# Deepening the input-tile ring from four to eight slots in a two-layer group-norm convolution kernel, with trip counts, statistics prefetch and next-window preparation steps re-timed

A Trainium2 kernel in raw Bass, reviewed for correctness before it was run.

## The reference

~~~python
import numpy as np
import jax
import jax.numpy as jnp
def _softmax(x, axis=-1):
    return jax.nn.softmax(x, axis=axis)
def _gelu(x):
    return jax.nn.gelu(x, approximate=True)
def _silu(x):
    return jax.nn.silu(x)
def _sigmoid(x):
    return jax.nn.sigmoid(x)
def _layernorm(x, axis=-1, eps=1e-5):
    m = jnp.mean(x, axis=axis, keepdims=True)
    v = jnp.var(x, axis=axis, keepdims=True)
    return (x - m) / jnp.sqrt(v + eps)
def _scatter_add(tgt, idx, src, axis=0):
    return tgt.at[idx].add(src)
def _segment_sum(src, seg, n):
    return jax.ops.segment_sum(src, seg, n)
kernel_name = 'mk_conv_preact_d2_conv_nchw8_71512b'
def setup_inputs(seed: int = 0):
    np.random.seed(seed)
    _w = jnp.asarray
    def _rec_inputs():
        import jax
        import jax.numpy as jnp
        _gk = jax.random.key(seed)
        x = -9.629e-05 + 1 * jax.random.normal(jax.random.fold_in(_gk, 1), (8, 8, 1024, 1024), jnp.float32)
        return x
    x = _rec_inputs()
    def _L0_conv_setup():
        import jax, jax.numpy as jnp
        import numpy as np
        import math
        B, C_IN, C_OUT = (32, 8, 8)
        H, W = (1024, 1024)
        KH, KW = (3, 3)
        STRIDE = 1
        PAD = 1
        key = jax.random.key(seed)
        k1, k2, k3 = jax.random.split(key, 3)
        stdv = math.sqrt(1.0 / (C_IN * KH * KW))
        x = jax.random.normal(k1, (B, C_IN, H, W), dtype=jnp.float32)
        weight = jax.random.uniform(k2, (C_OUT, C_IN, KH, KW), dtype=jnp.float32, minval=-stdv, maxval=stdv)
        bias = jax.random.uniform(k3, (C_OUT,), dtype=jnp.float32, minval=-stdv, maxval=stdv)
        return {'input': x, 'weight': weight, 'bias': bias}
    _L0_conv_all = _L0_conv_setup()
    _L0_conv_in = {k: v for k, v in _L0_conv_all.items() if k in ('weight', 'bias', )}
    del _L0_conv_all
    def _L1_conv_setup():
        import jax, jax.numpy as jnp
        import numpy as np
        key = jax.random.key(seed)
        k1, k2, k3 = jax.random.split(key, 3)
        x = jax.random.normal(k1, (16, 8, 1024, 1024), dtype=jnp.float32)
        weight = jax.random.normal(k2, (8, 8, 3, 3), dtype=jnp.float32) * 0.1
        bias = jax.random.normal(k3, (8,), dtype=jnp.float32) * 0.1
        return {'x': x, 'weight': weight, 'bias': bias}
    _L1_conv_all = _L1_conv_setup()
    _L1_conv_in = {k: v for k, v in _L1_conv_all.items() if k in ('weight', 'bias', )}
    del _L1_conv_all
    return {
        "x": x,
        "L0_conv_weight": _L0_conv_in["weight"],
        "L0_conv_bias": _L0_conv_in["bias"],
        "L1_conv_weight": _L1_conv_in["weight"],
        "L1_conv_bias": _L1_conv_in["bias"],
    }
def reference(x, L0_conv_weight, L0_conv_bias, L1_conv_weight, L1_conv_bias):
    import jax
    import jax.numpy as jnp
    def _L0_conv_ref(input, weight, bias):
        import jax, jax.numpy as jnp
        import numpy as np
        import math
        B, C_IN, C_OUT = (32, 8, 8)
        H, W = (1024, 1024)
        KH, KW = (3, 3)
        STRIDE = 1
        PAD = 1
        out = jax.lax.conv_general_dilated(input, weight, window_strides=(STRIDE, STRIDE), padding=[(PAD, PAD), (PAD, PAD)], dimension_numbers=('NCHW', 'OIHW', 'NCHW'))
        return out + bias[None, :, None, None]
    def _L1_conv_ref(x, weight, bias):
        import jax, jax.numpy as jnp
        import numpy as np
        out = jax.lax.conv_general_dilated(x, weight, window_strides=(1, 1), padding=((1, 1), (1, 1)), dimension_numbers=('NCHW', 'OIHW', 'NCHW'))
        return out + bias[None, :, None, None]
    def _gn(v, G=4, eps=1e-5):
        B_, C_, H_, W_ = v.shape
        g = v.reshape(B_, G, C_ // G, H_, W_)
        m = jnp.mean(g, axis=(2, 3, 4), keepdims=True)
        s = jnp.var(g, axis=(2, 3, 4), keepdims=True)
        return ((g - m) / jnp.sqrt(s + eps)).reshape(v.shape)
    def _ln_c(v, eps=1e-6):
        m = jnp.mean(v, axis=1, keepdims=True)
        s = jnp.var(v, axis=1, keepdims=True)
        return (v - m) / jnp.sqrt(s + eps)
    def _ln_t(v, eps=1e-5):
        m = jnp.mean(v, axis=-1, keepdims=True)
        s = jnp.var(v, axis=-1, keepdims=True)
        return (v - m) / jnp.sqrt(s + eps)
    def _to_tokens(v):
        B_, C_, H_, W_ = v.shape
        return v.reshape(B_, C_, H_ * W_).transpose(0, 2, 1)
    def _from_tokens(t, like):
        B_, C_, H_, W_ = like.shape
        return t.transpose(0, 2, 1).reshape(B_, C_, H_, W_)
    x = x + _L0_conv_ref(_gn(x), L0_conv_weight, L0_conv_bias)
    x = x + _L1_conv_ref(_gn(x), L1_conv_weight, L1_conv_bias)
    return x
_drawn_inputs = setup_inputs
def setup_inputs(seed=0):
    import zlib
    import numpy as np
    out = dict(_drawn_inputs(seed))
    spreads = {}
    factors = {}
    for name, (base, spread) in spreads.items():
        noise = np.random.default_rng([zlib.crc32(name.encode()), seed]).standard_normal(out[name].shape)
        drawn = base * np.exp(spread * noise) if base else spread * noise
        out[name] = jnp.asarray(drawn.astype(out[name].dtype))
    for name, factor in factors.items():
        out[name] = (out[name] * factor).astype(out[name].dtype)
    return out
~~~

## The kernel before

This version passed the check below.

Parts that the change does not touch are left out, as marked.

~~~python
from contextlib import ExitStack
import concourse.bass as bass
from concourse import mybir
F32 = mybir.dt.float32
ALU = mybir.AluOpType
ACT = mybir.ActivationFunctionType
AX_X = mybir.AxisListType.X
P = 128
HALF = P // 2
CH = 8
IMAGES = 8
SIDE = 1024
GROUPS = 4
GROUP_CH = CH // GROUPS
GROUP_SIZE = GROUP_CH * SIDE * SIDE
ROWS = P // CH
EPS = 1e-5
BANK = 512
KW = 3
ROWS_IN = 8
ROWS_OUT = 6
BANDS = 2
UNIT_ROWS = BANDS * ROWS_OUT
UNITS = SIDE // UNIT_ROWS
LAST = UNITS
STEPS = UNITS + 1
LAST_ROW = UNITS * UNIT_ROWS
LAST_ROWS = SIDE - LAST_ROW
LAST_MID = LAST_ROWS - 1
LAST_IN = SIDE - ROWS_IN
PAIRS = IMAGES // 2
BOTH = 2 * GROUPS
RING = 4
HEAD = 5
TRIPS = 15
TAIL = HEAD + TRIPS * RING
VALID = 16
OUT_ROWS = BANDS * ROWS_OUT * CH
STAT_ROWS = 256
X_TRIPS = TRIPS + 1
STATS = 2 * CH * SIDE // STAT_ROWS
STAT_SLOTS = 4
STAT_PARTS = STAT_ROWS * SIDE // P // BANK
PER_GROUP = STATS * STAT_PARTS // BOTH
PAIR = 2 * CH
COLS1 = VALID + CH * ROWS_OUT + VALID
INNER, TOP, BOTTOM = range(3)
FIRST, SECOND, LAST_BAND = range(3)
BLOCKS0 = (((8, 0, 1), (16, 1, 2), (32, 5, 2), (48, 3, 2)),
           ((0, 5, 2), (16, 1, 2), (32, 3, 2)),
           ((16, 5, 2), (48, 7, 1)))
PLACES = ((0, 8, 16, 24, 48, 56, 32, 40), (32, 40, 16, 24, 48, 56, 0, 8))
TAKEN_IN = (range(ROWS_IN), range(1, ROWS_IN), range(LAST_ROWS + 1))
MID_PARTS = 80
assert LAST_ROWS == 4 and TAIL <= UNITS - 18
class Window:
    def __init__(self, w, layer, pair, x_pair=None, x_each=0, x_first=0):
        self.w, self.layer, self.pair = w, layer, pair
        self.parity = w % 2
        self.image = 2 * pair
        self.x_pair, self.x_each, self.x_first = x_pair, x_each, x_first
WINDOWS = (Window(0, 0, 0, 1, 4, 0), Window(1, 0, 1, 2, 2, 0), Window(2, 1, 0, 2, 2, STATS // 2),
           Window(3, 0, 2, 3, 2, 0), Window(4, 1, 1, 3, 2, STATS // 2), Window(5, 0, 3),
           Window(6, 1, 2), Window(7, 1, 3))
def same_layer_before(win):
    return sum(v.layer == win.layer for v in WINDOWS[:win.w])
def x_tiles_before(win):
    return STATS + X_TRIPS * sum(v.x_each for v in WINDOWS[:win.w])
def x_uses_before(win, s):
    return STATS // STAT_SLOTS + X_TRIPS * sum(s < v.x_each for v in WINDOWS[:win.w])
def x_slot(win, j):
    if not win.x_each or j % (RING // win.x_each):
        return None
    return j * win.x_each // RING
class Unit:
    def __init__(self, win, b, k=0):
        self.win, self.b, self.k = win, b, k
        self.last = b == LAST
        self.n = k * RING + b
        self.kind = BOTTOM if self.last else TOP if isinstance(self.n, int) and b == 0 else INNER
        self.bank = b % 2
        at = win.w * STEPS + b
        self.slot, self.turn = at % RING, k + at // RING
        self.count = k * RING + at
        self.layer_count = k * RING + (same_layer_before(win) * STEPS + b)
        at = win.w * UNITS + b
        self.out_slot = RING if self.last else at % RING
        self.out_turn = k + at // RING
    def before(self, d):
        at = self.win.w * STEPS + self.b - d
        if at < 0:
            return None
        w, b = divmod(at, STEPS)
        return Unit(WINDOWS[w], b, self.k) if w == self.win.w else Unit(WINDOWS[w], b)
    def after(self, d):
        w, b = divmod(self.win.w * STEPS + self.b + d, STEPS)
        if w == len(WINDOWS):
            return None
        return Unit(WINDOWS[w], b, self.k) if w == self.win.w else Unit(WINDOWS[w], b)
    def out_before(self):
        if self.last:
            return Unit(WINDOWS[self.win.w - 1], LAST) if self.win.w else None
        at = self.win.w * UNITS + self.b - RING
        if at < 0:
            return None
        w, b = divmod(at, UNITS)
        return Unit(WINDOWS[w], b, self.k) if w == self.win.w else Unit(WINDOWS[w], b)
def last_stores(w):
    return sum(2 if v.layer == 0 else LAST_ROWS for v in WINDOWS[:w])
def in_order(engine, win, step):
    for b in range(HEAD):
        step(Unit(win, b), None)
    with engine.Fori(0, TRIPS) as k:
        for j in range(RING):
            step(Unit(win, HEAD + j, k), (j, k))
    for b in range(TAIL, STEPS):
        step(Unit(win, b), None)
def conv_preact_blocks(nc: bass.Bass, x: bass.AP, taps: bass.AP, bias_in: bass.AP,
                       group_sums: bass.AP, out: bass.AP):
    mid = nc.dram_tensor("mid_dram", (IMAGES, SIDE * CH, SIDE), F32).ap()
    x_rows = x.rearrange("n c h w -> (n c h) w")
    with ExitStack() as ctx:
        def sb(name, shape, dt=F32):
            return ctx.enter_context(nc.sbuf_tensor(name, shape, dt))
        def sem(name):
            return ctx.enter_context(nc.semaphore(name))
        x_tile = sb("x_tile", [P, RING, BANDS, SIDE + 2])
        out_tile = sb("out_tile", [P, RING + 1, 2, SIDE])
        stat_tile = sb("stat_tile", [P, STAT_SLOTS, STAT_PARTS * BANK])
        rows0 = sb("rows0", [P, KW + 1, HALF])
        band0 = sb("band0", [P, KW + 1, 3, HALF])
        rows1 = sb("rows1", [P, 3, KW, HALF])
        band1 = sb("band1", [P, 3, KW, COLS1])
        ident1 = sb("ident1", [P, COLS1])
        same_group = sb("same_group", [P, P])
        bias_col = sb("bias_col", [P, 2])
        one = sb("one", [P, HALF])
        own_group = sb("own_group", [P, 2, 2, BOTH])
        mid_group = sb("mid_group", [P, 3, GROUPS])
        average = sb("average", [P, P])
        wts0 = sb("wts0", [P, 2, KW, 3, HALF])
        wts1 = sb("wts1", [P, 2, 2, 3, KW, COLS1])
        bias0 = sb("bias0", [P, 2, 2, 2])
        bias1 = sb("bias1", [P, 2, 3])
        unused = sb("unused", [P, BANK])
        pad = sb("pad", [P, 2, BANDS, 2])
        ones = sb("ones", [P, BANDS, 2])
        bn_x = sb("bn_x", [P, STATS * STAT_PARTS, 6])
        bn_mid = sb("bn_mid", [P, 2, 2, STEPS * 2, 6])
        mv_x = sb("mv_x", [P, BOTH, 2])
        mv_mid = sb("mv_mid", [P, 3, 2, 2])
        share = sb("share", [P, 3, BOTH])
        mean = sb("mean", [P, BOTH])
        shift = sb("shift", [P, 3, BOTH])
        var = sb("var", [P, BOTH])
        root = sb("root", [P, BOTH])
        rstd = sb("rstd", [P, BOTH])
        newton = sb("newton", [P, BOTH])
        picked = sb("picked", [P, 2, 2, BOTH])
        own_mean = sb("own_mean", [P, 2])
        own_rstd = sb("own_rstd", [P, 2])
        taken = sb("taken", [P, 2])
        conv = ctx.enter_context(nc.psum_tensor("conv", [P, 2, 2, SIDE], F32))
        setup_loaded = sem("setup_loaded")
        SETUP = 16 * (3 * ROWS_IN + sum(len(rows) for rows in TAKEN_IN) + 2)
        bands_zeroed = sem("bands_zeroed")
        constants = sem("constants")
        CONSTANTS = 1 + 2 * (1 + ROWS_OUT) + 5 + 4 * 3
        x_loaded = [sem(f"x_loaded{s}") for s in range(RING)]
        stored = [sem(f"stored{s}") for s in range(RING)]
        stored_last = sem("stored_last")
        stat_loaded = [sem(f"stat_loaded{s}") for s in range(STAT_SLOTS)]
        stat_used = sem("stat_used")
        edge_loaded = sem("edge_loaded")
        first_halo, second_halo = sem("first_halo"), sem("second_halo")
        unit_begun, results_seen = sem("unit_begun"), sem("results_seen")
        conv_done = sem("conv_done")
        evicted_a = sem("evicted_a")
        evicted_v = sem("evicted_v")
        mid_taken = sem("mid_taken")
        mean_share, mean_summed, mean_read = sem("mean_share"), sem("mean_summed"), sem("mean_read")
        var_share, var_summed, var_read = sem("var_share"), sem("var_summed"), sem("var_read")
        root_done = sem("root_done")
        pad_known, pads_written = sem("pad_known"), sem("pads_written")
        taken_known, bias_summed = sem("taken_known"), sem("bias_summed")
        wts_ready = sem("wts_ready")
        chain = sem("chain")
        def row_in(unit, band):
            return LAST_IN if unit.last else unit.n * UNIT_ROWS + ROWS_OUT * band
        def halos_through(unit):
            return same_layer_before(unit.win) * UNITS + unit.n
        AGGREGATE, MEAN, VAR, ROOT, WEIGHTS = (TAIL + RING + d for d in (0, 5, 6, 8, 10))
        BIAS = WEIGHTS + 2
        block = ctx.enter_context(nc.Block())
        @block.sync
        def _(sp):
            def load_stat(pair, t, s, used=None):
                if used is not None:
                    sp.wait_ge(stat_used, used)
                sp.dma_start(stat_tile[:, s],
                             x_rows[bass.ds(t * STAT_ROWS + pair * (2 * CH * SIDE), STAT_ROWS), :]
                             .rearrange("(p a) w -> p (a w)", p=P)).then_inc(stat_loaded[s], 16)
            def window(win):
                def step(unit, in_loop):
                    if not in_loop and unit.b == HEAD - 1:
                        for s in range(win.x_each):
                            load_stat(win.x_pair, win.x_first + s, s,
                                      x_tiles_before(win) + s + 1 - win.x_each)
                    if in_loop and x_slot(win, in_loop[0]) is not None:
                        j, k = in_loop
                        s = x_slot(win, j)
                        load_stat(win.x_pair, k * win.x_each + (win.x_first + s + win.x_each), s,
                                  k * win.x_each + (x_tiles_before(win) + s + 1))
                in_order(sp, win, step)
            for s in range(STAT_SLOTS):
                load_stat(0, s, s)
            with sp.Fori(1, STATS // STAT_SLOTS) as k:
                for s in range(STAT_SLOTS):
                    load_stat(0, k * STAT_SLOTS + s, s, k * STAT_SLOTS + (s + 1 - STAT_SLOTS))
            for win in WINDOWS:
                window(win)
            for s in range(RING):
                sp.wait_ge(stored[s], 32 * len(range(s, len(WINDOWS) * UNITS, RING)))
            sp.wait_ge(stored_last, 16 * last_stores(len(WINDOWS)))
        @block.gpsimd
        def _(pool):
            pool.memset(rows0[:, KW, :], 0.0)
            pool.memset(ident1[:, :], 0.0)
            pool.memset(own_group[:, :, :, :], 0.0)
            pool.memset(mid_group[:, :, :], 0.0)
# ... lines 231 to 258 left out
            for region, steps, start, end, first, below in (
# ... lines 260 to 264 left out
                alone(pool.tensor_scalar(part, same_group[start:end, 0:CH:GROUP_CH],
                                         float(ROWS * GROUP_CH * P * steps * SIDE / GROUP_SIZE),
                                         0.0, ALU.mult, ALU.add))
                alone(pool.affine_select(part, part, [[0, GROUPS]], ALU.is_ge, 0.0, -first, 1))
                alone(pool.affine_select(part, part, [[0, GROUPS]], ALU.is_ge, 0.0, below - 1, -1))
            def wait_for_result(unit):
                pool.wait_ge(evicted_a, unit.count + 1)
                pool.sem_inc(results_seen)
                if unit.win.layer == 1:
                    pool.wait_ge(evicted_v, unit.layer_count + 1)
                    pool.sem_inc(results_seen)
            def store(unit):
                win, slot = unit.win, unit.out_slot
                if unit.last and win.layer == 0:
                    both = mid[win.image:win.image + 2].rearrange("n r w -> r n w")
                    first = CH + UNITS * OUT_ROWS
                    for at, part, rows in ((0, PAIR, PAIR), (PAIR, 3 * PAIR, CH)):
                        pool.dma_start(both[first + at:first + at + rows],
                                       out_tile[part:part + rows, slot, :]).then_inc(stored_last, 16)
                    return
                if win.layer == 0:
                    extra = CH if isinstance(unit.n, int) and unit.n == 0 else 0
                    for i in range(2):
                        pool.dma_start(mid[win.image + i, bass.ds(unit.n * OUT_ROWS + (CH - extra),
                                                                  OUT_ROWS + extra), :],
                                       out_tile[VALID - extra:VALID + OUT_ROWS, slot, i]) \
                            .then_inc(stored[slot], 16)
                    return
                pair = out[win.image:win.image + 2].rearrange("n c r w -> (n c) r w")
                if unit.last:
                    for r in range(LAST_ROWS):
                        pool.dma_start(pair[:, LAST_ROW + r, :],
                                       out_tile[VALID + r:VALID + OUT_ROWS:ROWS_OUT, slot, 0]) \
                          .then_inc(stored_last, 16)
                    return
                for band in range(BANDS):
                    row = unit.n * UNIT_ROWS + band * ROWS_OUT
                    pool.dma_start(pair[:, bass.ds(row, ROWS_OUT), :],
                                   out_tile[VALID:VALID + OUT_ROWS, slot, band]) \
                        .then_inc(stored[slot], 16)
            pads = [0]
            def write_pads(unit):
                pads[0] += 1
                earlier = unit.before(RING)
                if earlier is not None:
                    pool.wait_ge(conv_done, earlier.count + 1)
                pool.tensor_copy(x_tile[:, unit.slot, :, 0:SIDE + 2:SIDE + 1],
                                 pad[:, unit.win.parity]).then_inc(pads_written, 1)
            def copy_first_halo(unit):
                earlier = unit.before(1)
                pool.wait_ge(x_loaded[earlier.slot], (earlier.turn + 1) * 32)
                pool.sem_inc(results_seen)
                pool.wait_ge(pads_written, pads[0])
                pool.tensor_copy(x_tile[0:PAIR, unit.slot, :, 1:SIDE + 1],
                                 x_tile[HALF:HALF + PAIR, earlier.slot, :, 1:SIDE + 1]) \
                    .then_inc(first_halo, 1)
            pool.wait_ge(pad_known, 1)
            for b in range(RING):
                write_pads(Unit(WINDOWS[0], b))
            for win in WINDOWS:
                def step(unit, in_loop):
                    wait_for_result(unit)
                    store(unit)
                    following = unit.after(RING)
                    if following is not None and following.b < RING and not in_loop \
                            and following.win is not win:
                        if following.b == 0:
                            pool.wait_ge(pad_known, following.win.w + 1)
                        if win.layer == 1:
                            halo = unit if unit.last else unit.after(1)
                            pool.wait_ge(first_halo, halos_through(halo))
                        write_pads(following)
                    following = unit.after(2)
                    if following is not None and following.win.layer == 1 and following.b:
                        copy_first_halo(following)
                in_order(pool, win, step)
        @block.scalar
        def _(act):
            act.dma_start(bias_col[:, :], bias_in).then_inc(setup_loaded, 16)
            act.dma_start(same_group[:, :], group_sums[:, 0, :]).then_inc(setup_loaded, 16)
            act.wait_ge(bands_zeroed, 1)
            for r in range(ROWS_IN):
# ... lines 347 to 357 left out
            def evict(unit):
                win, slot, bank = unit.win, unit.out_slot, unit.bank
                act.wait_ge(conv_done, unit.count + 1)
                earlier = unit.out_before()
                if earlier is not None:
                    if unit.last:
                        act.wait_ge(stored_last, 16 * last_stores(win.w))
                    else:
                        act.wait_ge(stored[slot], unit.out_turn * 32)
                    if earlier.win.layer == 0:
                        act.wait_ge(mid_taken, earlier.layer_count + 1)
                if win.layer == 0:
                    parts = HALF if unit.last else P
                    for i in range(2):
                        last = act.activation(out_tile[0:parts, slot, i], conv[0:parts, bank, i],
                                              ACT.Identity,
                                              bias=bias0[0:parts, win.parity, int(unit.last),
                                                         i:i + 1])
                else:
                    last = act.activation(out_tile[:, slot, 0], conv[:, bank, 0], ACT.Identity,
                                          bias=bias1[:, win.parity, unit.kind:unit.kind + 1])
                last.then_inc(evicted_a, 1)
            def load(unit):
                win, slot = unit.win, unit.slot
                if win.layer == 0 and not unit.last:
                    for band in range(BANDS):
                        rows = x[win.image:win.image + 2, :, bass.ds(row_in(unit, band), ROWS_IN), :]
                        act.dma_start(x_tile[:, slot, band, 1:SIDE + 1],
                                      rows.rearrange("n c r w -> (n c) r w")) \
                            .then_inc(x_loaded[slot], 16)
                    return
                if win.layer == 0:
                    for i in range(2):
                        act.dma_start(x_tile[HALF * i:HALF * (i + 1), slot, 0, 1:SIDE + 1],
                                      x[win.image + i, :, LAST_IN:SIDE, :]) \
                            .then_inc(x_loaded[slot], 16)
                    return
                def load_rows(part, first, rows, done):
                    both = mid[win.image:win.image + 2, bass.ds(first, rows), :]
                    act.dma_start(x_tile[part:part + rows, slot, :, 1:SIDE + 1],
                                  both.rearrange("n r w -> r n w")).then_inc(done, 16)
                first = unit.n * OUT_ROWS + CH
                if unit.last:
                    load_rows(PAIR, first, PAIR, x_loaded[slot])
                    load_rows(3 * PAIR, first + PAIR, CH, x_loaded[slot])
                    return
                if unit.kind == TOP:
                    load_rows(CH, 0, CH, edge_loaded)
                load_rows(VALID, first, MID_PARTS, x_loaded[slot])
                load_rows(P - PAIR, first + MID_PARTS, PAIR, x_loaded[slot])
            def copy_second_halo(unit):
                act.wait_ge(x_loaded[unit.slot], (unit.turn + 1) * 32)
                act.activation(x_tile[HALF + HALF // 2:HALF + HALF // 2 + PAIR, unit.slot, :,
                                      1:SIDE + 1],
                               x_tile[HALF // 2:HALF // 2 + PAIR, unit.slot, :, 1:SIDE + 1],
                               ACT.Identity).then_inc(second_halo, 1)
            def wait_for_mid(win):
                done = next(v.w for v in WINDOWS if v.layer == 0 and v.pair == win.pair) + 1
                for s in range(RING):
                    act.wait_ge(stored[s], 32 * len(range(s, done * UNITS, RING)))
                act.wait_ge(stored_last, 16 * last_stores(done))
            def take_root(n):
                act.wait_ge(var_read, n + 1)
                act.activation(root[:, :], var[:, :], ACT.Sqrt).then_inc(root_done, 1)
            for b in range(RING):
                load(Unit(WINDOWS[0], b))
            take_root(0)
            for win in WINDOWS:
                act.wait_ge(wts_ready, win.w + 1)
                def step(unit, in_loop):
                    if not in_loop and unit.b == ROOT and win.w + 1 < len(WINDOWS):
                        take_root(win.w + 1)
                    evict(unit)
                    following = unit.after(RING)
                    if following is not None:
                        if following.b == 0 and following.win.layer == 1:
                            wait_for_mid(following.win)
                        neighbour = unit.after(1)
                        if win.layer == 1 and neighbour is not None and neighbour.win is win:
                            act.wait_ge(first_halo, halos_through(neighbour))
                        load(following)
                    following = unit.after(2)
                    if following is not None and following.win.layer == 1 and not following.last:
                        copy_second_halo(following)
                in_order(act, win, step)
        @block.tensor
        def _(pe):
            def mean_sum(n, bank):
                pe.wait_ge(mean_share, n + 1)
                regions = 1 if WINDOWS[n].layer == 0 else 3
                for region in range(regions):
                    last = nc.tensor.matmul(conv[:, bank, 1, BANK:BANK + BOTH], average[:, :],
# ... lines 450 to 452 left out
            def var_sum(n, bank):
                pe.wait_ge(var_share, n + 1)
                regions = 1 if WINDOWS[n].layer == 0 else 3
                for region in range(regions):
                    last = nc.tensor.matmul(conv[:, bank, 1, BANK:BANK + BOTH], average[:, :],
# ... lines 458 to 462 left out
            def bias_sum(n, bank):
                pe.wait_ge(taken_known, n + 1)
                if WINDOWS[n].layer == 0:
                    for kind, band, layout in ((0, 0, FIRST), (0, 1, SECOND), (1, 0, LAST_BAND)):
                        for i in range(2):
# ... lines 468 to 470 left out
                            for kw in range(KW):
                                last = nc.tensor.matmul(to, band0[half, kw, layout],
                                                        taken[half, 0:1], start=(kw == 0),
                                                        stop=(kw == KW - 1))
                else:
                    for kind in range(3):
                        for i in range(2):
# ... lines 478 to 482 left out
                            last = nc.tensor.matmul(to, ident1[0:HALF, own(i)],
                                                    bias_col[0:HALF, 1:2], start=False, stop=True)
                last.then_inc(bias_summed, 1)
            def wait_for_bank(earlier):
                pe.wait_ge(evicted_a, earlier.count + 1)
                if earlier.win.layer == 1:
                    pe.wait_ge(evicted_v, earlier.layer_count + 1)
            def convolve(unit, read=None):
                win, slot, bank = unit.win, unit.slot, unit.bank
                pe.wait_ge(x_loaded[slot], (unit.turn + 1) * 32)
                if win.layer == 1:
                    if unit.kind == TOP:
                        pe.wait_ge(edge_loaded, 16 * (same_layer_before(win) + 1))
                    else:
                        pe.wait_ge(first_halo, halos_through(unit))
                    if not unit.last:
                        pe.wait_ge(second_halo, halos_through(unit) + 1)
                if isinstance(unit.n, int) and unit.n < RING:
                    pe.wait_ge(pads_written, win.w * RING + unit.n + 1)
                pe.sem_inc(unit_begun)
                for c in range(0, SIDE, BANK):
                    if c and read is not None:
                        pe.wait_ge(*read)
                    for kw in range(KW):
                        for half in range(1 if unit.last and win.layer else 2):
                            for middle in range(1 if unit.last and not win.layer else 2):
                                if win.layer == 0:
                                    i, band = half, middle
                                    weights = wts0[HALF * i:HALF * (i + 1), win.parity, kw,
                                                   LAST_BAND if unit.last else band]
                                    to = conv[HALF * band:HALF * (band + 1), bank, i, c:c + BANK]
                                else:
                                    band, i = half, middle
                                    weights = wts1[HALF * band:HALF * (band + 1), win.parity, i,
                                                   INNER if band else unit.kind, kw, own(i)]
                                    to = conv[HALF * i:HALF * (i + 1), bank, band, c:c + BANK]
                                last = nc.tensor.matmul(
                                    to, weights,
                                    x_tile[HALF * half:HALF * (half + 1), slot, middle,
                                           c + kw:c + kw + BANK],
                                    start=(kw == 0), stop=(kw == KW - 1))
                last.then_inc(conv_done, 1)
            pe.wait_ge(setup_loaded, SETUP)
            pe.wait_ge(constants, CONSTANTS)
            mean_sum(0, 0)
            var_sum(0, 1)
            bias_sum(0, 0)
            for win in WINDOWS:
                pe.wait_ge(wts_ready, win.w + 1)
                def step(unit, in_loop):
                    earlier = unit.before(2)
                    if earlier is not None:
                        wait_for_bank(earlier)
                    read = None
                    if not in_loop and win.w + 1 < len(WINDOWS):
                        if unit.b == MEAN:
                            mean_sum(win.w + 1, unit.bank)
                            read = mean_read, win.w + 2
                        if unit.b == VAR:
                            var_sum(win.w + 1, unit.bank)
                            read = var_read, win.w + 2
# ... lines 544 to 546 left out
                    convolve(unit, read)
                in_order(pe, win, step)
        @block.vector
        def _(dve):
# ... lines 551 to 554 left out
            def wait_for_all():
                dve.wait_ge(chain, steps[0])
            def take_x(t, s):
                for q in range(STAT_PARTS):
                    last = dve.bn_stats(
# ... lines 560 to 562 left out
            def take_mid(unit):
                parts = HALF if unit.last else P
                dve.wait_ge(evicted_a, unit.count + 1)
                for i in range(2):
                    for h in range(SIDE // BANK):
                        last = dve.bn_stats(
                            bn_mid[0:parts, unit.win.pair % 2, i, bass.ds(unit.n * 2 + h, 1), :]
# ... lines 570 to 572 left out
            def evict(unit):
# ... lines 574 to 576 left out
                win, slot, bank = unit.win, unit.out_slot, unit.bank
                dve.wait_ge(conv_done, unit.count + 1)
                earlier = unit.out_before()
                if earlier is not None:
                    dve.wait_ge(stored[slot], unit.out_turn * 32)
                    if earlier.win.layer == 0:
                        dve.wait_ge(mid_taken, earlier.layer_count + 1)
                dve.tensor_scalar(out_tile[:, slot, 1], conv[:, bank, 1],
                                  bias1[:, win.parity, INNER:INNER + 1], None, ALU.add) \
# ... lines 586 to 590 left out
            def aggregate_mid(of, region, i):
                first, end = ((0, 2 * UNITS), (2 * UNITS, 2 * STEPS), (0, 2))[region]
                return dve.bn_aggr(mv_mid[:, region, i, :],
                                   bn_mid[:, of.pair % 2, i, first:end, :]
                                   .rearrange("p a b -> p (a b)"))
            def mean_shares(n):
                of = WINDOWS[n]
                wait_for_all()
                if of.layer == 0:
# ... lines 600 to 607 left out
            def var_shares(n, bank):
                of = WINDOWS[n]
                dve.wait_ge(mean_summed, n + 1)
                after_all(dve.tensor_copy(mean[:, :], conv[:, bank, 1, BANK:BANK + BOTH]))
# ... lines 612 to 643 left out
            def make_weights(n):
                win = WINDOWS[n]
                layer, parity = win.layer, win.parity
                dve.wait_ge(root_done, n + 1)
# ... lines 648 to 674 left out
                if layer == 0:
# ... lines 676 to 678 left out
                    dve.tensor_tensor(wts0[:, parity, 1], wts0[:, parity, 1], band0[:, KW], ALU.add)
                else:
                    for i in range(2):
                        last = dve.tensor_scalar(wts1[:, parity, i], band1[:, :, :, :],
# ... lines 683 to 689 left out
            def make_bias(n, bank):
                win = WINDOWS[n]
                dve.wait_ge(bias_summed, n + 1)
                if win.layer == 0:
                    for kind, parts in ((0, P), (1, HALF)):
                        for i in range(2):
                            last = dve.tensor_scalar(bias0[0:parts, win.parity, kind, i:i + 1],
                                                     conv[0:parts, bank, i,
                                                          BANK + kind:BANK + kind + 1],
                                                     bias_col[0:parts, 0:1], None, ALU.add)
                else:
                    last = dve.tensor_copy(bias1[:, win.parity], conv[:, bank, 0, BANK:BANK + 3])
                last.then_inc(wts_ready, 1)
# ... lines 703 to 716 left out
            after_all(last)
            with dve.Fori(0, STATS // STAT_SLOTS) as k:
                for s in range(STAT_SLOTS):
                    dve.wait_ge(stat_loaded[s], (k + 1) * 16)
                    take_x(k * STAT_SLOTS + s, s)
            dve.wait_ge(stat_used, STATS)
            for g in range(BOTH):
                last = aggregate_x(g)
# ... lines 725 to 743 left out
            for win in WINDOWS:
                n = win.w + 1
                following = WINDOWS[n] if n < len(WINDOWS) else None
                def prepare(b):
                    if following is None:
                        return
                    at = b - AGGREGATE
                    if 0 <= at < 4:
                        if at == 0:
                            if following.layer == 0:
                                dve.wait_ge(stat_used, x_tiles_before(following))
                            else:
                                dve.wait_ge(mid_taken, (following.pair + 1) * STEPS)
                        if following.layer == 0:
                            for g in range(2 * at, 2 * at + 2):
                                last = aggregate_x(g)
                        elif at < 2:
                            last = aggregate_mid(following, 0, at)
                        else:
                            aggregate_mid(following, at - 1, 0)
                            last = aggregate_mid(following, at - 1, 1)
                        after_all(last)
                        if at == 3:
                            mean_shares(n)
                    if b == MEAN:
                        var_shares(n, b % 2)
                    if b == VAR:
                        variance(n, b % 2)
                    if b == WEIGHTS:
                        make_weights(n)
                    if b == BIAS:
                        make_bias(n, b % 2)
                def step(unit, in_loop):
                    if not in_loop:
                        prepare(unit.b)
                    j, k = in_loop or (unit.b - TAIL, TRIPS)
                    if 0 <= j < RING and x_slot(win, j) is not None:
                        s = x_slot(win, j)
                        dve.wait_ge(stat_loaded[s], (k + (x_uses_before(win, s) + 1)) * 16)
                        take_x(k * win.x_each + (win.x_first + s), s)
                    if win.layer:
                        evict(unit)
                    else:
                        take_mid(unit)
                in_order(dve, win, step)
def _taps(weight, np):
    return np.transpose(np.asarray(weight)[:, :, ::-1, :], (1, 3, 2, 0)).reshape(CH, KW, -1)
def _group_sums(np):
    channel, row = np.arange(P) % CH, np.arange(P) // CH
    same = (channel[:, None] // GROUP_CH) == (channel[None, :] // GROUP_CH)
    inner = (row >= 1) & (row <= ROWS - 2)
    parts = (same / (ROWS * GROUP_CH), same * inner[:, None] / GROUP_SIZE,
             same * (row == 0)[:, None] / GROUP_SIZE,
             same * (row == ROWS - 1)[:, None] / GROUP_SIZE)
    return np.ascontiguousarray(np.stack(parts, axis=1), dtype=np.float32)
def kernel(x, L0_conv_weight, L0_conv_bias, L1_conv_weight, L1_conv_bias):
    import numpy as np
# ... lines 801 to 803 left out
    arrays = {
# ... lines 805 to 807 left out
        "bias_dram": np.ascontiguousarray(np.tile(biases, (ROWS, 1))),
# ... lines 809 to 811 left out
    args = [nc.dram_tensor(name, a.shape, mybir.dt.from_np(a.dtype), kind="ExternalInput").ap()
            for name, a in arrays.items()]
    out = nc.dram_tensor("out_dram", (IMAGES, CH, SIDE, SIDE), F32, kind="ExternalOutput").ap()
# ... lines 815 to 818 left out
~~~

## The change

The change gives the convolution input its own ring, `X_RING = 8`, so that loads of `x` and of the intermediate run eight units ahead of the matmuls instead of four, while the output ring stays at `RING = 4`. Loops now advance eight units per trip for seven trips, and the statistics tiles for the following pair stream through their four slots at eight or four tiles per trip. The steps that prepare the next window's mean, variance, root, weights and bias are moved later and packed closer, so that they follow the last statistics tile and still finish inside the window.

~~~diff
--- before.py
+++ after.py
@@ -30,11 +30,12 @@
 LAST_IN = SIDE - ROWS_IN
 PAIRS = IMAGES // 2
 BOTH = 2 * GROUPS
 RING = 4
-HEAD = 5
-TRIPS = 15
-TAIL = HEAD + TRIPS * RING
+X_RING = 8
+HEAD = X_RING + 1
+TRIPS = 7
+TAIL = HEAD + TRIPS * X_RING
 VALID = 16
 OUT_ROWS = BANDS * ROWS_OUT * CH
 STAT_ROWS = 256
 X_TRIPS = TRIPS + 1
@@ -58,35 +59,33 @@
         self.w, self.layer, self.pair = w, layer, pair
         self.parity = w % 2
         self.image = 2 * pair
         self.x_pair, self.x_each, self.x_first = x_pair, x_each, x_first
-WINDOWS = (Window(0, 0, 0, 1, 4, 0), Window(1, 0, 1, 2, 2, 0), Window(2, 1, 0, 2, 2, STATS // 2),
-           Window(3, 0, 2, 3, 2, 0), Window(4, 1, 1, 3, 2, STATS // 2), Window(5, 0, 3),
+WINDOWS = (Window(0, 0, 0, 1, 8, 0), Window(1, 0, 1, 2, 4, 0), Window(2, 1, 0, 2, 4, STATS // 2),
+           Window(3, 0, 2, 3, 4, 0), Window(4, 1, 1, 3, 4, STATS // 2), Window(5, 0, 3),
            Window(6, 1, 2), Window(7, 1, 3))
 def same_layer_before(win):
     return sum(v.layer == win.layer for v in WINDOWS[:win.w])
 def x_tiles_before(win):
     return STATS + X_TRIPS * sum(v.x_each for v in WINDOWS[:win.w])
-def x_uses_before(win, s):
-    return STATS // STAT_SLOTS + X_TRIPS * sum(s < v.x_each for v in WINDOWS[:win.w])
-def x_slot(win, j):
-    if not win.x_each or j % (RING // win.x_each):
+def x_tile_of(win, j):
+    if not win.x_each or j % (X_RING // win.x_each):
         return None
-    return j * win.x_each // RING
+    return j * win.x_each // X_RING
 class Unit:
     def __init__(self, win, b, k=0):
         self.win, self.b, self.k = win, b, k
         self.last = b == LAST
-        self.n = k * RING + b
+        self.n = k * X_RING + b
         self.kind = BOTTOM if self.last else TOP if isinstance(self.n, int) and b == 0 else INNER
         self.bank = b % 2
         at = win.w * STEPS + b
-        self.slot, self.turn = at % RING, k + at // RING
-        self.count = k * RING + at
-        self.layer_count = k * RING + (same_layer_before(win) * STEPS + b)
+        self.slot, self.turn = at % X_RING, k + at // X_RING
+        self.count = k * X_RING + at
+        self.layer_count = k * X_RING + (same_layer_before(win) * STEPS + b)
         at = win.w * UNITS + b
         self.out_slot = RING if self.last else at % RING
-        self.out_turn = k + at // RING
+        self.out_turn = k * (X_RING // RING) + at // RING
     def before(self, d):
         at = self.win.w * STEPS + self.b - d
         if at < 0:
             return None
@@ -110,9 +109,9 @@
 def in_order(engine, win, step):
     for b in range(HEAD):
         step(Unit(win, b), None)
     with engine.Fori(0, TRIPS) as k:
-        for j in range(RING):
+        for j in range(X_RING):
             step(Unit(win, HEAD + j, k), (j, k))
     for b in range(TAIL, STEPS):
         step(Unit(win, b), None)
 def conv_preact_blocks(nc: bass.Bass, x: bass.AP, taps: bass.AP, bias_in: bass.AP,
@@ -123,9 +122,9 @@
         def sb(name, shape, dt=F32):
             return ctx.enter_context(nc.sbuf_tensor(name, shape, dt))
         def sem(name):
             return ctx.enter_context(nc.semaphore(name))
-        x_tile = sb("x_tile", [P, RING, BANDS, SIDE + 2])
+        x_tile = sb("x_tile", [P, X_RING, BANDS, SIDE + 2])
         out_tile = sb("out_tile", [P, RING + 1, 2, SIDE])
         stat_tile = sb("stat_tile", [P, STAT_SLOTS, STAT_PARTS * BANK])
         rows0 = sb("rows0", [P, KW + 1, HALF])
         band0 = sb("band0", [P, KW + 1, 3, HALF])
@@ -165,9 +164,9 @@
         SETUP = 16 * (3 * ROWS_IN + sum(len(rows) for rows in TAKEN_IN) + 2)
         bands_zeroed = sem("bands_zeroed")
         constants = sem("constants")
         CONSTANTS = 1 + 2 * (1 + ROWS_OUT) + 5 + 4 * 3
-        x_loaded = [sem(f"x_loaded{s}") for s in range(RING)]
+        x_loaded = [sem(f"x_loaded{s}") for s in range(X_RING)]
         stored = [sem(f"stored{s}") for s in range(RING)]
         stored_last = sem("stored_last")
         stat_loaded = [sem(f"stat_loaded{s}") for s in range(STAT_SLOTS)]
         stat_used = sem("stat_used")
@@ -188,9 +187,9 @@
         def row_in(unit, band):
             return LAST_IN if unit.last else unit.n * UNIT_ROWS + ROWS_OUT * band
         def halos_through(unit):
             return same_layer_before(unit.win) * UNITS + unit.n
-        AGGREGATE, MEAN, VAR, ROOT, WEIGHTS = (TAIL + RING + d for d in (0, 5, 6, 8, 10))
+        AGGREGATE, MEAN, VAR, ROOT, WEIGHTS = (TAIL + X_RING + d for d in (0, 4, 5, 7, 8))
         BIAS = WEIGHTS + 2
         block = ctx.enter_context(nc.Block())
         @block.sync
         def _(sp):
@@ -201,17 +200,18 @@
                              x_rows[bass.ds(t * STAT_ROWS + pair * (2 * CH * SIDE), STAT_ROWS), :]
                              .rearrange("(p a) w -> p (a w)", p=P)).then_inc(stat_loaded[s], 16)
             def window(win):
                 def step(unit, in_loop):
-                    if not in_loop and unit.b == HEAD - 1:
-                        for s in range(win.x_each):
-                            load_stat(win.x_pair, win.x_first + s, s,
-                                      x_tiles_before(win) + s + 1 - win.x_each)
-                    if in_loop and x_slot(win, in_loop[0]) is not None:
-                        j, k = in_loop
-                        s = x_slot(win, j)
-                        load_stat(win.x_pair, k * win.x_each + (win.x_first + s + win.x_each), s,
-                                  k * win.x_each + (x_tiles_before(win) + s + 1))
+                    if not in_loop and unit.b == HEAD - 1 and win.x_each:
+                        for i in range(STAT_SLOTS):
+                            load_stat(win.x_pair, win.x_first + i, i,
+                                      x_tiles_before(win) + i + 1 - STAT_SLOTS)
+                    j, k = in_loop or (unit.b - TAIL, TRIPS)
+                    i = x_tile_of(win, j) if 0 <= j < X_RING else None
+                    if i is not None and (in_loop or i + STAT_SLOTS < win.x_each):
+                        load_stat(win.x_pair, k * win.x_each + (win.x_first + i + STAT_SLOTS),
+                                  i % STAT_SLOTS,
+                                  k * win.x_each + (x_tiles_before(win) + i + 1))
                 in_order(sp, win, step)
             for s in range(STAT_SLOTS):
                 load_stat(0, s, s)
             with sp.Fori(1, STATS // STAT_SLOTS) as k:
@@ -304,9 +304,9 @@
                         .then_inc(stored[slot], 16)
             pads = [0]
             def write_pads(unit):
                 pads[0] += 1
-                earlier = unit.before(RING)
+                earlier = unit.before(X_RING)
                 if earlier is not None:
                     pool.wait_ge(conv_done, earlier.count + 1)
                 pool.tensor_copy(x_tile[:, unit.slot, :, 0:SIDE + 2:SIDE + 1],
                                  pad[:, unit.win.parity]).then_inc(pads_written, 1)
@@ -318,16 +318,16 @@
                 pool.tensor_copy(x_tile[0:PAIR, unit.slot, :, 1:SIDE + 1],
                                  x_tile[HALF:HALF + PAIR, earlier.slot, :, 1:SIDE + 1]) \
                     .then_inc(first_halo, 1)
             pool.wait_ge(pad_known, 1)
-            for b in range(RING):
+            for b in range(X_RING):
                 write_pads(Unit(WINDOWS[0], b))
             for win in WINDOWS:
                 def step(unit, in_loop):
                     wait_for_result(unit)
                     store(unit)
-                    following = unit.after(RING)
-                    if following is not None and following.b < RING and not in_loop \
+                    following = unit.after(X_RING)
+                    if following is not None and following.b < X_RING and not in_loop \
                             and following.win is not win:
                         if following.b == 0:
                             pool.wait_ge(pad_known, following.win.w + 1)
                         if win.layer == 1:
@@ -418,18 +418,18 @@
                 act.wait_ge(stored_last, 16 * last_stores(done))
             def take_root(n):
                 act.wait_ge(var_read, n + 1)
                 act.activation(root[:, :], var[:, :], ACT.Sqrt).then_inc(root_done, 1)
-            for b in range(RING):
+            for b in range(X_RING):
                 load(Unit(WINDOWS[0], b))
             take_root(0)
             for win in WINDOWS:
                 act.wait_ge(wts_ready, win.w + 1)
                 def step(unit, in_loop):
                     if not in_loop and unit.b == ROOT and win.w + 1 < len(WINDOWS):
                         take_root(win.w + 1)
                     evict(unit)
-                    following = unit.after(RING)
+                    following = unit.after(X_RING)
                     if following is not None:
                         if following.b == 0 and following.win.layer == 1:
                             wait_for_mid(following.win)
                         neighbour = unit.after(1)
@@ -496,10 +496,10 @@
                     else:
                         pe.wait_ge(first_halo, halos_through(unit))
                     if not unit.last:
                         pe.wait_ge(second_halo, halos_through(unit) + 1)
-                if isinstance(unit.n, int) and unit.n < RING:
-                    pe.wait_ge(pads_written, win.w * RING + unit.n + 1)
+                if isinstance(unit.n, int) and unit.n < X_RING:
+                    pe.wait_ge(pads_written, win.w * X_RING + unit.n + 1)
                 pe.sem_inc(unit_begun)
                 for c in range(0, SIDE, BANK):
                     if c and read is not None:
                         pe.wait_ge(*read)
@@ -776,12 +776,14 @@
                 def step(unit, in_loop):
                     if not in_loop:
                         prepare(unit.b)
                     j, k = in_loop or (unit.b - TAIL, TRIPS)
-                    if 0 <= j < RING and x_slot(win, j) is not None:
-                        s = x_slot(win, j)
-                        dve.wait_ge(stat_loaded[s], (k + (x_uses_before(win, s) + 1)) * 16)
-                        take_x(k * win.x_each + (win.x_first + s), s)
+                    i = x_tile_of(win, j) if 0 <= j < X_RING else None
+                    if i is not None:
+                        s = i % STAT_SLOTS
+                        turn = (x_tiles_before(win) + i) // STAT_SLOTS + 1
+                        dve.wait_ge(stat_loaded[s], (k * (win.x_each // STAT_SLOTS) + turn) * 16)
+                        take_x(k * win.x_each + (win.x_first + i), s)
                     if win.layer:
                         evict(unit)
                     else:
                         take_mid(unit)
~~~

## The check

The check is the build for the chip, then a run in the instruction-level simulator with its race detector on. The run must end, and the outputs must be finite and agree with the reference within bounds. The ways it can end:

A. it passes
B. a data race: two accesses to the same memory (SBUF, PSUM or DRAM) that nothing orders, a PSUM bank conflict among them
C. a semaphore race: a wait that different increments can meet, or an increment or clear that is not ordered with a wait and can change what the wait sees
D. deadlock or hang: instructions wait on each other for ever, whether the build finds the cycle, the simulator stops, or the run times out
E. NaN or inf turns up in an output or on the way
F. wrong values: finite, but they differ from the reference by more than the check allows
G. a read of memory that was never written or still holds another tile's data, or an access out of bounds
H. the build refuses the kernel: no space, an operand or instruction that the hardware rules do not allow, or a check of the builder such as low-precision accumulation
I. the chip stops the program with an error

## The review, before the run

**Sizes and trips.** `HEAD = 9`, `TRIPS = 7`, `TAIL = 65`, `UNITS = 85`, `STEPS = 86`. The assertion `TAIL <= UNITS - 18` holds (65 <= 67). `x_tile` grows to 8·2·1026·4 = 65,664 bytes per partition. All tensors sum to about 192,000 bytes, under the roughly 208 KiB usable on trn2 (SBUF page of the Trainium skill).

**Unit arithmetic.** `slot = at % X_RING` and `turn = k + at // X_RING` agree over trips. `out_turn = k * (X_RING // RING) + at // RING` advances by two per trip, which is right for four output slots. `bank = b % 2` holds because eight and 86 are even. `after(X_RING)` inside the loop reaches n = 72 at most.

**Statistics tiles.** With `x_each = 8`, 4 + 7·8 + 4 = 64 tiles are loaded; with 4, 4 + 7·4 = 32. DVE takes the same numbers. Slot `i % 4` is reloaded only after `stat_used` passes its previous tile. `turn` starts from 64, 128, 160, 192 and 224, all multiples of four. The last tile is taken by step 72 and `AGGREGATE` is 73. Safe.

**x_loaded.** Each unit adds 32 to its slot. The next load into the slot follows `evict(unit)`, which waits for `conv_done`; in layer 1 it also follows `first_halo` of the neighbour. No overlapping turns.

**Mid reads.** `wait_for_mid` now runs at step 78, but the layer-0 window it needs has always ended by then. Safe.

**Pads.** There are eight writes per window, matching `win.w * X_RING + unit.n + 1`. Each waits for the slot's last convolution. Slots and columns are safe; the timing is not.

**Least trusted place: `pool.wait_ge(pad_known, following.win.w + 1)`.** It runs when `unit.after(X_RING)` is the next window's unit 0. That was step 82 and is now step 78. The preparation moved the other way: `MEAN` 74→77, `VAR` 75→78, `ROOT` 77→80, `WEIGHTS` 79→81, `BIAS` 81→83.

The line that raises `pad_known` is not shown. The pad is the own-group mean. `own_mean` and `picked` are declared after `rstd` and `newton`, and `pad_known` is declared after `root_done`. This points to `make_weights`, after `dve.wait_ge(root_done, n + 1)`. The old assertion also fits: it gives `WEIGHTS <= 81`, just before the old pool wait at 82.

Take window 2 (layer 1, window 3 to follow):

- Pool at step 78 stores unit 78 and then waits for `pad_known >= 4`. `copy_first_halo` for unit 80 comes later in that same step, so `first_halo` stops at unit 79.
- PE does the mean sum at 77 and the variance sum at 78, convolves 79, then stops in unit 80 on `pe.wait_ge(first_halo, halos_through(unit))`.
- ACT at step 79 evicts 79, then waits for `first_halo` of neighbour 80 before `load(following)`. It never reaches step 80, where `take_root` raises `root_done`.
- DVE at step 80 waits in `evict` for `conv_done` of 80. It never reaches `prepare(81)` and `make_weights`.

So pool waits for DVE, DVE for PE and ACT, and both of those for pool. It is a closed cycle.

Layer-0 windows escape it. They need no halos, evictions up to 82 need only stores through 78, and DVE reaches step 81. The old timing escaped too, because `ROOT = 77` and `WEIGHTS = 79` come before pool's step 82. With `ROOT = 79` and `WEIGHTS = 80` the new ring would just clear it.

The cycle vanishes only if `pad_known` is raised in `var_shares` or `variance` (DVE steps 77 and 78). The hidden lines leave that open, but `own_mean` is not needed there.

**Sums in PSUM.** The `read` waits still hold the second half of the bank until DVE has read the small sums. Parity is passed consistently by `b % 2`. Numerics are unchanged.

Chances: A 15%, B 3%, C 2%, D 76%, E 0.5%, F 1.5%, G 0.5%, H 1%, I 0.5%.

Forecast: D

## The result

The version deadlocked.

~~~text
DeadlockException: Deadlock detected!
simulate(): machine quiescent with 5 timeline(s) still parked — deadlock:
  core 0 I-11395: parked on SemWait { wait: SyncWait { sync_type: semaphore, id: 122, ant_name: Some("first_halo"), wait_mode: sem_ge_imm, wait_value: Some(80), wait_reg: None }, receive_overhead_ns: 12 }
  core 0 I-1718: parked on SemWait { wait: SyncWait { sync_type: semaphore, id: 137, ant_name: Some("pad_known"), wait_mode: sem_ge_imm, wait_value: Some(4), wait_reg: None }, receive_overhead_ns: 8 }
  core 0 I-19580: parked on SemWait { wait: SyncWait { sync_type: semaphore, id: 126, ant_name: Some("conv_done"), wait_mode: sem_ge_imm, wait_value: Some(253), wait_reg: None }, receive_overhead_ns: 11 }
  core 0 I-21698: parked on SemWait { wait: SyncWait { sync_type: semaphore, id: 120, ant_name: Some("stat_used"), wait_mode: sem_ge_reg, wait_value: None, wait_reg: Some("SP_tmp_407") }, receive_overhead_ns: 0 }
  core 0 I-5615: parked on SemWait { wait: SyncWait { sync_type: semaphore, id: 122, ant_name: Some("first_halo"), wait_mode: sem_ge_imm, wait_value: Some(80), wait_reg: None }, receive_overhead_ns: 4 }
  Core 0: PL waits for DVE, DVE waits for PE, PE waits for PL.
  The program has branches, so an instruction said to be still to come may never run.
  Core 0: PL is stuck at I-1718 (EventSemaphore, just before kernel.py:311): pad_known (Sem137) is 3 and must be >= 4. DVE I-19606 (TensorScalarPtr, kernel.py:672) would add 1, but comes 17 instructions after I-19580, where DVE is stuck; 4 more instructions would add to it.
  Core 0: DVE is stuck at I-19580 (EventSemaphore, just before kernel.py:584): conv_done (Sem126) is 252 and must be >= 253. PE I-11419 (Matmult, kernel.py:519) would add 1, but comes 24 instructions after I-11395, where PE is stuck; 195 more instructions would add to it.
  Core 0: PE is stuck at I-11395 (EventSemaphore, just before kernel.py:519): first_halo (Sem122) is 79 and must be >= 80. PL I-1723 (TensorCopy, kernel.py:318) would add 1, but comes 3 instructions after I-1718, where PL is stuck; 116 more instructions would add to it.
  Core 0: ACT is stuck at I-5615 (DMACopy, kernel.py:385): first_halo (Sem122) is 79 and must be >= 80. PL I-1723 (TensorCopy, kernel.py:318) would add 1, but comes 3 instructions after I-1718, where PL is stuck; 116 more instructions would add to it.
[cut]
~~~

## The repair

A later version passed the same check. Against the failing version:

~~~diff
--- before.py
+++ after.py
@@ -182,19 +182,19 @@
         root_done = sem("root_done")
         pad_known, pads_written = sem("pad_known"), sem("pads_written")
         taken_known, bias_summed = sem("taken_known"), sem("bias_summed")
         wts_ready = sem("wts_ready")
         chain = sem("chain")
         def row_in(unit, band):
             return LAST_IN if unit.last else unit.n * UNIT_ROWS + ROWS_OUT * band
         def halos_through(unit):
             return same_layer_before(unit.win) * UNITS + unit.n
-        AGGREGATE, MEAN, VAR, ROOT, WEIGHTS = (TAIL + X_RING + d for d in (0, 4, 5, 7, 8))
+        AGGREGATE, MEAN, VAR, ROOT, WEIGHTS = (TAIL + X_RING + d for d in (0, 4, 5, 6, 7))
         BIAS = WEIGHTS + 2
         block = ctx.enter_context(nc.Block())
         @block.sync
         def _(sp):
             def load_stat(pair, t, s, used=None):
                 if used is not None:
                     sp.wait_ge(stat_used, used)
                 sp.dma_start(stat_tile[:, s],
                              x_rows[bass.ds(t * STAT_ROWS + pair * (2 * CH * SIDE), STAT_ROWS), :]
@@ -296,49 +296,50 @@
                         pool.dma_start(pair[:, LAST_ROW + r, :],
                                        out_tile[VALID + r:VALID + OUT_ROWS:ROWS_OUT, slot, 0]) \
                           .then_inc(stored_last, 16)
                     return
                 for band in range(BANDS):
                     row = unit.n * UNIT_ROWS + band * ROWS_OUT
                     pool.dma_start(pair[:, bass.ds(row, ROWS_OUT), :],
                                    out_tile[VALID:VALID + OUT_ROWS, slot, band]) \
                         .then_inc(stored[slot], 16)
-            pads = [0]
+            pads, copied = [0], [0]
             def write_pads(unit):
                 pads[0] += 1
                 earlier = unit.before(X_RING)
                 if earlier is not None:
                     pool.wait_ge(conv_done, earlier.count + 1)
                 pool.tensor_copy(x_tile[:, unit.slot, :, 0:SIDE + 2:SIDE + 1],
                                  pad[:, unit.win.parity]).then_inc(pads_written, 1)
             def copy_first_halo(unit):
                 earlier = unit.before(1)
                 pool.wait_ge(x_loaded[earlier.slot], (earlier.turn + 1) * 32)
                 pool.sem_inc(results_seen)
                 pool.wait_ge(pads_written, pads[0])
                 pool.tensor_copy(x_tile[0:PAIR, unit.slot, :, 1:SIDE + 1],
                                  x_tile[HALF:HALF + PAIR, earlier.slot, :, 1:SIDE + 1]) \
                     .then_inc(first_halo, 1)
+                if isinstance(unit.n, int):
+                    copied[0] = halos_through(unit)
             pool.wait_ge(pad_known, 1)
             for b in range(X_RING):
                 write_pads(Unit(WINDOWS[0], b))
             for win in WINDOWS:
                 def step(unit, in_loop):
                     wait_for_result(unit)
                     store(unit)
-                    following = unit.after(X_RING)
+                    following = unit.after(RING)
                     if following is not None and following.b < X_RING and not in_loop \
-                            and following.win is not win:
+                            and (following.win is not win or win.w):
                         if following.b == 0:
                             pool.wait_ge(pad_known, following.win.w + 1)
-                        if win.layer == 1:
-                            halo = unit if unit.last else unit.after(1)
-                            pool.wait_ge(first_halo, halos_through(halo))
+                        if copied[0]:
+                            pool.wait_ge(first_halo, copied[0])
                         write_pads(following)
                     following = unit.after(2)
                     if following is not None and following.win.layer == 1 and following.b:
                         copy_first_halo(following)
                 in_order(pool, win, step)
         @block.scalar
         def _(act):
             act.dma_start(bias_col[:, :], bias_in).then_inc(setup_loaded, 16)
             act.dma_start(same_group[:, :], group_sums[:, 0, :]).then_inc(setup_loaded, 16)
~~~

## Which parts matter

Each of these was run through the same check:

- only the part of the repair at lines 191 to 191 (from `AGGREGATE, MEAN, VAR, ROOT, WEIGHTS = (TAIL + X_RING + d for d in (0, `) of the failing version: passed the check
- only the part of the repair at lines 305 to 305 (from `pads = [0]`) of the failing version: deadlocked, as before

## Why

The fault is one ordering between two engines. The pool's wait for the next window's pads moved four steps earlier, and the preparation that answers it moved two to four steps later.

**Where the waiter stands.** In the pool's step, `following = unit.after(X_RING)` reaches the next window's unit 0 at step 78, since 78 + 8 = 86 = `STEPS`. With `RING` it was step 82. There the pool runs `pool.wait_ge(pad_known, following.win.w + 1)`. Later in the same step comes `copy_first_halo(following)` with `unit.after(2)`, the copy for unit 80.

**Where the holder stands.** The message puts the missing increment of `pad_known` at kernel.py:672. By the line numbering this is inside `make_weights`, after `dve.wait_ge(root_done, n + 1)`. In the failing version `TAIL + X_RING` is 73, so `ROOT` is 80 and `WEIGHTS` is 81. The DVE calls `make_weights` at the top of step 81, after step 80's `evict`. ACT calls `take_root` at the top of step 80.

**The message in numbers.** `pad_known` "is 3 and must be >= 4", so the following window is 3 and the current one is 2, the first layer-1 window. All four cycle-related waits fit it:

- Pool waits in step 78. It has copied halos through unit 79, so `first_halo` is 79.
- PE waits for `first_halo` >= 80 before unit 80's matmuls. The 24 matmuls of that unit end in the `conv_done` increment.
- DVE waits for `conv_done` >= 253. Unit 80 of window 2 has count 2·86 + 80 = 252, so DVE is in step 80's `evict`, one step short of `make_weights`.
- ACT waits for `first_halo` >= 80 in step 79, just before `load(following)`. It is one step short of `take_root`.

The pool waits for DVE, DVE for PE, PE for the pool. ACT hangs off the same halo and would block `root_done` as well. SP waits on `stat_used` for tiles that the stopped DVE has not consumed; it is a bystander.

**Why only here.** Layer-0 windows need no halo, so DVE reaches step 81 while the pool waits. In layer 1, a pool stopped at step 78 lets convolutions finish through unit 79. That lets ACT reach the top of step 79 and DVE the top of step 80. So the limits are `ROOT <= 79` and `WEIGHTS <= 80`, and both values were one too large. With the old ring the pool waited at 82 and the values were 77 and 79.

**The repair.** The line `(TAIL + X_RING + d for d in (0, 4, 5, 6, 7))` gives 79 and 80. Run alone, it passed. It is a cure: the increment now lies ahead of anything that needs halo 80. It sits exactly at the limit. By the count above both moves are needed, since `ROOT` or `WEIGHTS` alone would leave the other one step late (not run). `BIAS` follows to 82.

The change `pads, copied = [0], [0]` alone deadlocked as before; it only adds a variable. The remaining pool lines were not run by themselves. `unit.after(RING)` puts the pad wait back at step 82, after DVE's step 81, so it should also break the cycle (not run). The new `copied[0]` wait and the condition `or win.w` serve that later timing. The run of line 191 shows that none of them is needed for the check.

## On a chip

It would hang on a chip too, because every link of the cycle is a semaphore wait placed by the code ahead of the increment that would satisfy the next one, and no timing can change that order. The Trainium skill's page on debugging hangs lists an unsatisfiable set of semaphore waits as a kernel-level cause of hangs, which end in an execution timeout.

## The review in hindsight

The review was right, and the deciding step was to set the pool's wait against the preparation steps as numbers: "That was step 82 and is now step 78. The preparation moved the other way". It then chose window 2, the first layer-1 window. From there it placed the pool at step 78, PE in unit 80, ACT in step 79 and DVE in step 80; the tool's values 4, 80, 80 and 253 are those places.

It could not see the line that raises `pad_known`, and inferred `make_weights` from what the pad holds and from the declaration order. The message's line 672 confirms this. Its remark that "`ROOT = 79` and `WEIGHTS = 80` the new ring would just clear it" is the line that passed when run alone.

One small looseness: "DVE for PE and ACT". DVE was parked on `conv_done` alone, which PE raises. ACT's `root_done` would have been the next obstacle, and the tool's cycle has only pool, DVE and PE.

## What to carry to other kernels

When a ring is deepened, every wait placed a ring's depth of units ahead moves earlier by the difference. For each such wait, write down the step of the waiter and the step of the increment that answers it, before and after the change.
Then ask which work the waiting engine still owes later in the same step, here the halo copy, and how far the other engines can run without it; the answering increment must come before that point. Do this for each kind of window, because here the first two windows, both of layer 0, got through and the first layer-1 window closed the cycle.
